# Filler matmuls that keep TensorE clocked up through its waits, the last two fold products pulled forward, and two side jobs moved one attention unit later

A Trainium2 kernel in raw Bass, reviewed for correctness before it was run.

## The reference

~~~python
import numpy as np
import jax
import jax.numpy as jnp
def _softmax(x, axis=-1):
    return jax.nn.softmax(x, axis=axis)
def _gelu(x):
    return jax.nn.gelu(x, approximate=True)
def _silu(x):
    return jax.nn.silu(x)
def _sigmoid(x):
    return jax.nn.sigmoid(x)
def _layernorm(x, axis=-1, eps=1e-05):
    m = jnp.mean(x, axis=axis, keepdims=True)
    v = jnp.var(x, axis=axis, keepdims=True)
    return (x - m) / jnp.sqrt(v + eps)
def _scatter_add(tgt, idx, src, axis=0):
    return tgt.at[idx].add(src)
def _segment_sum(src, seg, n):
    return jax.ops.segment_sum(src, seg, n)
kernel_name = 'mk_conv_attn_hybrid_d2_conv_nchw256_r2_5ba38e'
def setup_inputs(seed: int=0):
    np.random.seed(seed)
    _w = jnp.asarray
    def _rec_inputs():
        import jax
        import jax.numpy as jnp
        _gk = jax.random.key(seed)
        x = -0.0005207 + 1.001 * jax.random.normal(jax.random.fold_in(_gk, 1), (2, 128, 32, 32), jnp.float32)
        return x
    x = _rec_inputs()
    def _L0_conv_setup():
        import jax, jax.numpy as jnp
        import numpy as np
        KS = 7
        P = 3
        EPS = 1e-05
        def _unfold(xp, H, W, ks):
            i = jnp.arange(H)[:, None, None, None] + jnp.arange(ks)[None, None, :, None]
            j = jnp.arange(W)[None, :, None, None] + jnp.arange(ks)[None, None, None, :]
            return xp[:, :, i, j]
        key = jax.random.key(seed)
        ks = jax.random.split(key, 9)
        B, Cin, Cout, H, W = (2, 128, 128, 32, 32)
        s = 1.0 / np.sqrt(Cin)
        return {'x': jax.random.normal(ks[0], (B, Cin, H, W), dtype=jnp.float32), 'wq': jax.random.normal(ks[1], (Cout, Cin), dtype=jnp.float32) * s, 'bq': jax.random.normal(ks[2], (Cout,), dtype=jnp.float32) * 0.01, 'wk': jax.random.normal(ks[3], (Cout, Cin), dtype=jnp.float32) * s, 'bk': jax.random.normal(ks[4], (Cout,), dtype=jnp.float32) * 0.01, 'wv': jax.random.normal(ks[5], (Cout, Cin), dtype=jnp.float32) * s, 'bv': jax.random.normal(ks[6], (Cout,), dtype=jnp.float32) * 0.01, 'gamma': jnp.ones((Cout,), dtype=jnp.float32), 'beta': jnp.zeros((Cout,), dtype=jnp.float32)}
    _L0_conv_all = _L0_conv_setup()
    _L0_conv_in = {k: v for k, v in _L0_conv_all.items() if k in ('wq', 'bq', 'wk', 'bk', 'wv', 'bv', 'gamma', 'beta')}
    del _L0_conv_all
    def _L1_attn_setup():
        import jax, jax.numpy as jnp
        import numpy as np
        B, N, D, H = (4, 512, 128, 8)
        key = jax.random.key(seed)
        k1, k2, k3 = jax.random.split(key, 3)
        x = jax.random.normal(k1, (B, N, D), dtype=jnp.float32)
        Wqkv = jax.random.normal(k2, (D, 3 * D * H), dtype=jnp.float32) * 0.02
        bqkv = jnp.zeros((3 * D * H,), dtype=jnp.float32)
        W0 = jax.random.normal(k3, (D * H, D), dtype=jnp.float32) * 0.02
        b0 = jnp.zeros((D,), dtype=jnp.float32)
        return {'x': x, 'Wqkv': Wqkv, 'bqkv': bqkv, 'W0': W0, 'b0': b0}
    _L1_attn_all = _L1_attn_setup()
    _L1_attn_in = {k: v for k, v in _L1_attn_all.items() if k in ('Wqkv', 'bqkv', 'W0', 'b0')}
    del _L1_attn_all
    def _L1_ffn_setup():
        import math
        import jax, jax.numpy as jnp
        import numpy as np
        CAPACITY_FACTOR = 1.25
        TOP_K = 2
        LN_EPS = 1e-05
        def _layer_norm(x, gamma, beta):
            mu = jnp.mean(x, axis=-1, keepdims=True)
            var = jnp.var(x, axis=-1, keepdims=True)
            return (x - mu) * jax.lax.rsqrt(var + LN_EPS) * gamma + beta
        key = jax.random.key(seed)
        ks = jax.random.split(key, 4)
        B, S, D, F, E = (8, 2048, 128, 256, 8)
        x = jax.random.normal(ks[0], (B, S, D), dtype=jnp.float32)
        Wr = jax.random.normal(ks[1], (D, E), dtype=jnp.float32) / np.sqrt(D)
        br = jnp.zeros((E,), jnp.float32)
        W1 = jax.random.normal(ks[2], (E, D, F), dtype=jnp.float32) / np.sqrt(D)
        b1 = jnp.zeros((E, F), jnp.float32)
        W2 = jax.random.normal(ks[3], (E, F, D), dtype=jnp.float32) / np.sqrt(F)
        b2 = jnp.zeros((E, D), jnp.float32)
        gamma = jnp.ones((D,), jnp.float32)
        beta = jnp.zeros((D,), jnp.float32)
        return {'x': x, 'Wr': Wr, 'br': br, 'W1': W1, 'b1': b1, 'W2': W2, 'b2': b2, 'gamma': gamma, 'beta': beta}
    _L1_ffn_all = _L1_ffn_setup()
    _L1_ffn_in = {k: v for k, v in _L1_ffn_all.items() if k in ('Wr', 'br', 'W1', 'b1', 'W2', 'b2', 'gamma', 'beta')}
    del _L1_ffn_all
    return {'x': x, 'L0_conv_wq': _L0_conv_in['wq'], 'L0_conv_bq': _L0_conv_in['bq'], 'L0_conv_wk': _L0_conv_in['wk'], 'L0_conv_bk': _L0_conv_in['bk'], 'L0_conv_wv': _L0_conv_in['wv'], 'L0_conv_bv': _L0_conv_in['bv'], 'L0_conv_gamma': _L0_conv_in['gamma'], 'L0_conv_beta': _L0_conv_in['beta'], 'L1_attn_Wqkv': _L1_attn_in['Wqkv'], 'L1_attn_bqkv': _L1_attn_in['bqkv'], 'L1_attn_W0': _L1_attn_in['W0'], 'L1_attn_b0': _L1_attn_in['b0'], 'L1_ffn_Wr': _L1_ffn_in['Wr'], 'L1_ffn_br': _L1_ffn_in['br'], 'L1_ffn_W1': _L1_ffn_in['W1'], 'L1_ffn_b1': _L1_ffn_in['b1'], 'L1_ffn_W2': _L1_ffn_in['W2'], 'L1_ffn_b2': _L1_ffn_in['b2'], 'L1_ffn_gamma': _L1_ffn_in['gamma'], 'L1_ffn_beta': _L1_ffn_in['beta']}
def reference(x, L0_conv_wq, L0_conv_bq, L0_conv_wk, L0_conv_bk, L0_conv_wv, L0_conv_bv, L0_conv_gamma, L0_conv_beta, L1_attn_Wqkv, L1_attn_bqkv, L1_attn_W0, L1_attn_b0, L1_ffn_Wr, L1_ffn_br, L1_ffn_W1, L1_ffn_b1, L1_ffn_W2, L1_ffn_b2, L1_ffn_gamma, L1_ffn_beta):
    import jax
    import jax.numpy as jnp
    def _L0_conv_ref(x, wq, bq, wk, bk, wv, bv, gamma, beta):
        import jax, jax.numpy as jnp
        import numpy as np
        KS = 7
        P = 3
        EPS = 1e-05
        def _unfold(xp, H, W, ks):
            i = jnp.arange(H)[:, None, None, None] + jnp.arange(ks)[None, None, :, None]
            j = jnp.arange(W)[None, :, None, None] + jnp.arange(ks)[None, None, None, :]
            return xp[:, :, i, j]
        B, Cin, H, W = x.shape
        C = wq.shape[0]
        k2 = KS * KS
        q = jnp.einsum('bchw,oc->bohw', x, wq) + bq[None, :, None, None]
        k = jnp.einsum('bchw,oc->bohw', x, wk) + bk[None, :, None, None]
        v = jnp.einsum('bchw,oc->bohw', x, wv) + bv[None, :, None, None]
        pad = ((0, 0), (0, 0), (P, P), (P, P))
        kp = jnp.pad(k, pad)
        vp = jnp.pad(v, pad)
        ku = _unfold(kp, H, W, KS).reshape(B, C, k2, H, W)
        vu = _unfold(vp, H, W, KS).reshape(B, C, k2, H, W)
        frac = jnp.einsum('bchw,bcphw->bhwp', q, ku)
        frac = jnp.where(frac != 0, frac, -jnp.inf)
        attn = jax.nn.softmax(frac, axis=-1)
        out = jnp.einsum('bhwp,bcphw->bchw', attn, vu)
        mean = out.mean(axis=(0, 2, 3), keepdims=True)
        var = out.var(axis=(0, 2, 3), keepdims=True)
        out = (out - mean) * jax.lax.rsqrt(var + EPS)
        out = out * gamma[None, :, None, None] + beta[None, :, None, None]
        return jax.nn.relu(out)
    def _L1_attn_ref(x, Wqkv, bqkv, W0, b0):
        import jax, jax.numpy as jnp
        import numpy as np
        B, N, D, H = (4, 512, 128, 8)
        b, n, d = x.shape
        h = Wqkv.shape[1] // (3 * d)
        qkv = x @ Wqkv + bqkv
        q, k, v = jnp.reshape(qkv, (3, b, n, d, h))
        score = jnp.einsum('bnqh,btqh->bnth', q, k) * d ** (-0.5)
        attn = jax.nn.softmax(score, axis=1)
        av = jnp.einsum('bnnh,bnqh->bnqh', attn, v)
        out = av.reshape(b, n, d * h) @ W0 + b0
        return out
    def _L1_ffn_ref(x, Wr, br, W1, b1, W2, b2, gamma, beta):
        import math
        import jax, jax.numpy as jnp
        import numpy as np
        CAPACITY_FACTOR = 1.25
        TOP_K = 2
        LN_EPS = 1e-05
        def _layer_norm(x, gamma, beta):
            mu = jnp.mean(x, axis=-1, keepdims=True)
            var = jnp.var(x, axis=-1, keepdims=True)
            return (x - mu) * jax.lax.rsqrt(var + LN_EPS) * gamma + beta
        B, S, D = x.shape
        E = Wr.shape[1]
        N = B * S
        K = TOP_K
        logits = jnp.mean(x, axis=1) @ Wr + br
        routing_weights = jax.nn.softmax(logits, axis=-1)
        capacity = float(math.ceil(N * CAPACITY_FACTOR / E))
        expected_loads = routing_weights.sum(axis=0) * (N / B)
        scale = jnp.where(expected_loads > capacity, capacity / expected_loads, 1.0)
        routing_weights = jax.nn.softmax(routing_weights * scale, axis=-1)
        rw_tok = jnp.broadcast_to(routing_weights[:, None, :], (B, S, E)).reshape(N, E)
        top_w, top_i = jax.lax.top_k(rw_tok, K)
        top_w = jax.nn.softmax(top_w, axis=-1)
        xf = x.reshape(N, D)
        h = jax.nn.gelu(jnp.einsum('nd,edf->enf', xf, W1) + b1[:, None, :], approximate=False)
        y = jnp.einsum('enf,efd->end', h, W2) + b2[:, None, :]
        w_dense = jnp.zeros((N, E), x.dtype).at[jnp.arange(N)[:, None], top_i].add(top_w)
        out = jnp.einsum('ne,end->nd', w_dense, y).reshape(B, S, D)
        out = _layer_norm(out + x, gamma, beta)
        return out
    def _gn(v, G=32, eps=1e-05):
        B_, C_, H_, W_ = v.shape
        g = v.reshape(B_, G, C_ // G, H_, W_)
        m = jnp.mean(g, axis=(2, 3, 4), keepdims=True)
        s = jnp.var(g, axis=(2, 3, 4), keepdims=True)
        return ((g - m) / jnp.sqrt(s + eps)).reshape(v.shape)
    def _ln_c(v, eps=1e-06):
        m = jnp.mean(v, axis=1, keepdims=True)
        s = jnp.var(v, axis=1, keepdims=True)
        return (v - m) / jnp.sqrt(s + eps)
    def _ln_t(v, eps=1e-05):
        m = jnp.mean(v, axis=-1, keepdims=True)
        s = jnp.var(v, axis=-1, keepdims=True)
        return (v - m) / jnp.sqrt(s + eps)
    def _to_tokens(v):
        B_, C_, H_, W_ = v.shape
        return v.reshape(B_, C_, H_ * W_).transpose(0, 2, 1)
    def _from_tokens(t, like):
        B_, C_, H_, W_ = like.shape
        return t.transpose(0, 2, 1).reshape(B_, C_, H_, W_)
    x = x + _L0_conv_ref(_gn(x), L0_conv_wq, L0_conv_bq, L0_conv_wk, L0_conv_bk, L0_conv_wv, L0_conv_bv, L0_conv_gamma, L0_conv_beta)
    t = _to_tokens(x)
    t = t + _L1_attn_ref(_ln_t(t), L1_attn_Wqkv, L1_attn_bqkv, L1_attn_W0, L1_attn_b0)
    t = t + _L1_ffn_ref(_ln_t(t), L1_ffn_Wr, L1_ffn_br, L1_ffn_W1, L1_ffn_b1, L1_ffn_W2, L1_ffn_b2, L1_ffn_gamma, L1_ffn_beta)
    x = _from_tokens(t, x)
    return x
_drawn_inputs = setup_inputs
def setup_inputs(seed=0):
    import zlib
    import numpy as np
    out = dict(_drawn_inputs(seed))
    spreads = {'L0_conv_gamma': (1.0, 0.2),
     'L0_conv_beta': (0.0, 0.1),
     'L1_attn_bqkv': (0.0, 2.0),
     'L1_attn_b0': (0.0, 0.269),
     'L1_ffn_br': (0.0, 0.8),
     'L1_ffn_b1': (0.0, 0.397),
     'L1_ffn_b2': (0.0, 0.27),
     'L1_ffn_gamma': (1.0, 0.2),
     'L1_ffn_beta': (0.0, 0.447)}
    factors = {'L0_conv_bq': 3.374,
     'L0_conv_bk': 200.0,
     'L0_conv_bv': 200.0,
     'L1_attn_Wqkv': 64.0,
     'L1_attn_W0': 64.0}
    for name, (base, spread) in spreads.items():
        noise = np.random.default_rng([zlib.crc32(name.encode()), seed]).standard_normal(out[name].shape)
        drawn = base * np.exp(spread * noise) if base else spread * noise
        out[name] = jnp.asarray(drawn.astype(out[name].dtype))
    for name, factor in factors.items():
        out[name] = (out[name] * factor).astype(out[name].dtype)
    return out
~~~

## The kernel before

This version passed the check below.

Parts that the change does not touch are left out, as marked.

~~~python
from contextlib import ExitStack
import concourse.bass as bass
from concourse import mybir
F32 = mybir.dt.float32
BF16 = mybir.dt.bfloat16
F32R = mybir.dt.float32r
U32 = mybir.dt.uint32
ALU = mybir.AluOpType
ACT = mybir.ActivationFunctionType
AX_X = mybir.AxisListType.X
P = 128
NEG = -1.0e30
BIG = 3.0e38
BAND_KEYS = 362
def build(nc, t):
    x_in, out = t["x"], t["out"]
    B, C, H, W = x_in.shape
    HW = H * W
    N = B * HW
    assert C == P and W == 32 and B == 2
    GN_SIZE = C // 32
    BAND = BAND_KEYS
    KEYS = 3 * P
    BLOCKS = HW // P
    RUN = 16
    LINES = HW // RUN
    SHEARED = HW + RUN * RUN
    BUFS = 4
    D = C
    HEADS = t["L1_attn_Wqkv"].shape[1] // (3 * D)
    GROUP_AT = [0]
    for r in range(3):
        GROUP_AT.append(GROUP_AT[-1] + (HW - r + 2) // 3)
    SCORE_SCALE = float(D) ** -0.5
    TILES = HW // P
    PER_IMAGE = TILES
    E = t["L1_ffn_Wr"].shape[1]
    FF = t["L1_ffn_W1"].shape[2]
    FC = FF // P
    TOPK = 2
    CAPACITY = float(-(-N * 1.25 // E))
# ... lines 42 to 54 left out
    with ctx:
        def sb(name, shape, dt=F32):
            return ctx.enter_context(nc.sbuf_tensor(name, shape, dt))
        def sem(name):
            return ctx.enter_context(nc.semaphore(name))
        ps = ctx.enter_context(nc.psum_tensor("ps", [P, 8 * 512], F32))
        def bank(n, lo=0, hi=512, rows=P):
            return ps[0:rows, n * 512 + lo:n * 512 + hi]
        def slot(n, lo=0, hi=1024):
            return ps[:, n * 1024 + lo:n * 1024 + hi]
        ident = sb("ident", [P, P])
        ident_b = sb("ident_b", [P, P], BF16)
        ones = sb("ones", [P, P])
        mean_w = sb("mean_w", [P, P])
        group_w = sb("group_w", [P, P])
        apart_w = sb("apart_w", [P, P])
        head_sel = sb("head_sel", [9 * HEADS, HEADS, P], BF16)
        x = sb("x", [P, N])
        conv_wT = sb("conv_wT", [P, 3, C])
        conv_ws = sb("conv_ws", [P, 2, 3, C])
        conv_b = sb("conv_b", [P, 3, 2])
        NVEC = 8
        NROWS = NVEC + E * FC + E
        NCOLS = NROWS + 3 * HEADS
        cols = sb("cols", [P, NCOLS])
        VEC = {n: cols[:, i:i + 1] for i, n in enumerate(
# ... lines 81 to 94 left out
        with ExitStack() as conv_only:
            conv_k_hi, conv_k_lo = (
                conv_only.enter_context(nc.sbuf_tensor(n, [P, 2, HW], F32R)) for n in ("conv_k_hi", "conv_k_lo"))
# ... lines 98 to 104 left out
        ROWS = N // P
# ... lines 106 to 112 left out
        with ExitStack() as early:
            probs = early.enter_context(nc.sbuf_tensor("probs", [P, BUFS, KEYS], F32))
            probsT = early.enter_context(nc.sbuf_tensor("probsT", [P, BUFS, KEYS], F32))
            conv_q_hi = early.enter_context(nc.sbuf_tensor("conv_q_hi", [P, N], F32R))
            conv_q_lo = early.enter_context(nc.sbuf_tensor("conv_q_lo", [P, N], F32R))
        with ExitStack() as middle:
            kT_hi, kT_lo, qT_hi, qT_lo = (
                middle.enter_context(nc.sbuf_tensor(n, [P, 2, HW], F32R)) for n in ("kT_hi", "kT_lo", "qT_hi", "qT_lo"))
        with ExitStack() as values_phase:
            t1, _, xs = (values_phase.enter_context(nc.sbuf_tensor(n, shape, F32)) for n, shape in (
# ... lines 123 to 132 left out
        with ExitStack() as key_input:
            xk = key_input.enter_context(nc.sbuf_tensor("xk", [P, 2, HW], F32))
        fold = sb("fold", [P, HEADS, 3, D])
        with ExitStack() as conv_mask:
            band = conv_mask.enter_context(nc.sbuf_tensor("band_sb", [P, PER_IMAGE, BAND], BF16))
            wvT = conv_mask.enter_context(nc.sbuf_tensor("wvT", [P, HEADS, 3, C], F32))
# ... lines 139 to 154 left out
        FOLD_BANKS = 3 * HEADS // 4
        FOLD_AT = (6, 7, 1, 2, 6, 7)
        VB_BANK = 0
# ... lines 158 to 165 left out
        b2s = sb("b2s", [P, 2, TOPK])
        hid = conv_o[:, :].rearrange("p (n f c) -> p n f c", n=2, f=FC)
        tokens_out = xv[:, :, :].rearrange("p b n -> p (b n)")
        xq_in, xk_in = ([sem(f"{n}_landed{b}") for b in range(2)] for n in ("xq", "xk"))
        x_in_sem = sem("x_landed")
        mask_in = sem("mask_landed")
        conv_w_in, cols_in, wqkv_in, wvT_in, w0_in, ffn_in = (sem(n) for n in (
            "conv_w_landed", "cols_landed", "wqkv_landed", "wvT_landed", "w0_landed", "ffn_landed"))
        out_sem = sem("out_stored")
        consts, ident_made = sem("consts"), sem("ident_made")
        pool_step, dve_step = sem("pool_step"), sem("dve_step")
        gn_stats, gn_apart, gn_square, gn_var, gn_root, gn_rstd = (sem(n) for n in (
            "gn_stats", "gn_apart", "gn_square", "gn_var", "gn_root", "gn_rstd"))
        ws_ready = [sem(f"ws_ready{b}") for b in range(2)]
        cb_ps, cb_sb = (sem(n) for n in ("cb_ps", "cb_sb"))
        k_ps, k_sb, k_lo_sb, q_ps, q_sb, q_lo_sb, v_ps, v_sb = (sem(n) for n in (
            "k_ps", "k_sb", "k_lo_sb", "q_ps", "q_sb", "q_lo_sb", "v_ps", "v_sb"))
        zeroed, folded = sem("zeroed"), sem("folded")
        cs_ps, cg_sb, cm_sb, ce_sb, cr_sb, cn_sb, ct_ps, ct_sb, co_ps, cx_sb = (
            sem(n) for n in ("cs_ps", "cg_sb", "cm_sb", "ce_sb", "cr_sb", "cn_sb", "ct_ps", "ct_sb", "co_ps", "cx_sb"))
        bn_stats, bn_root = (sem(n) for n in ("bn_stats", "bn_root"))
        bn_aff, bn_relu, bn_scaled, x1_ready = (sem(n) for n in ("bn_aff", "bn_relu", "bn_scaled", "x1_ready"))
        f_m_ps, f_m_sb = (sem(n) for n in ("fold_m_ps", "fold_m_sb"))
        vb3_ready, norm_consts = sem("vb3_ready"), sem("norm_consts")
        vb_ps, vb_sb, vbT_ps, vbT_sb = (sem(n) for n in ("vb_ps", "vb_sb", "vbT_ps", "vbT_sb"))
        def ln_sems(k):
            return {n: sem(f"ln{k}_{n}") for n in (
                "mean", "centred", "square", "var", "sqrt", "rstd", "spread", "out")}
        LN = [ln_sems(k) for k in range(3)]
        k_hi, k_split, q_hi, q_full, q_split = (sem(n) for n in ("k_hi", "k_split", "q_hi", "q_full", "q_split"))
        job_ps, exp_done, tile_maxed = (sem(n) for n in ("job_ps", "exp_done", "tile_maxed"))
        bq_ready = sem("bq_ready")
# ... lines 198 to 207 left out
        LN_PARTS = [((0, 1), (2, 3)), ((0, 1), (2, 3)), ((0, 1, 2), (3,))]
        CONV_TILES = N // P
        LAG_T, LAG_V = 2, 3
        CONV_STEPS = CONV_TILES + LAG_V
        CHUNKS = HW // 512
# ... lines 213 to 222 left out
        FIRST_JOBS = (("k", 0), ("q", 0), ("k", 1))
        STEP_JOB = {0: ("v", 0), 1: ("q", 1), 2: ("v", 1), 4: ("k", 2), 5: ("q", 2), 6: ("k", 3), 7: ("v", 2),
                    9: ("q", 3), 10: ("v", 3)}
        STEP_OF = {job: s for s, job in STEP_JOB.items()}
        JOB_BANK = dict(zip(FIRST_JOBS, (6, 7, 5))) | {job: 6 + n % 2 for n, job in enumerate(STEP_JOB.values())}
        PREVIOUS_IN_BANK = dict(zip(STEP_JOB.values(), FIRST_JOBS[:2] + tuple(STEP_JOB.values())))
# ... lines 229 to 232 left out
        THIRDS = ((0, 22, 0), (22, 43, 2), (43, 64, 1))
        UNITS = 2 * HEADS
        SLOTS = 4
        def unit(u):
            return u // HEADS, u % HEADS
        def unit_jobs(u):
            jobs = []
            for n in range(TILES):
                if n == 1 and u + 1 < UNITS:
                    jobs += [("keys", u + 1, 0), ("queries", u + 1, 0)]
                for kind, at in EXTRA_AT.items():
                    if at == (u, n):
                        jobs.append((kind, 0, 0))
                jobs.append(("score", u, n))
            return jobs
        EXTRA_AT = {"spread": (0, 4), "biases": (1, 4), "turned": (HEADS + 1, 4)}
        JOBS = [("queries", 0, 0), ("keys", 0, 0)] + [job for u in range(UNITS) for job in unit_jobs(u)]
        JOB_AT = {job: g for g, job in enumerate(JOBS)}
        def job_slot(job):
            return JOB_AT[job] % SLOTS
        SUMS_SLOT = (3, 2)
        block = ctx.enter_context(nc.Block())
        @block.sync
        def _(sp):
            for b in range(2):
                sp.dma_start(xq[:, b * HW:(b + 1) * HW], t["x_queries"][:, b, :]).then_inc(xq_in[b], 16)
                sp.dma_start(xk[:, b, :], t["x_keys"][:, b, :]).then_inc(xk_in[b], 16)
            sp.wait_ge(xq_in[1], 16)
            sp.dma_start(wqkv[:, :, :, :], t["qkv_weights"]).then_inc(wqkv_in, 16)
            sp.dma_start(wvT[:, :, :, :], t["qkv_weights_T"]).then_inc(wvT_in, 16)
# ... lines 263 to 278 left out
        def _(pool):
            g = nc.gpsimd
            count = [0]
            def step(inst):
                inst.then_inc(pool_step, 1)
                count[0] += 1
                pool.wait_ge(pool_step, count[0])
            g.memset(norm_eps[:, :], 1e-5).then_inc(norm_consts, 1)
            step(g.memset(ident[:, :], 0.0))
# ... lines 288 to 323 left out
            g.tensor_scalar(bqkv_q[:, :, :], bqkv[:, :, :], SCORE_SCALE, None, ALU.mult).then_inc(bq_ready, 1)
            pool.wait_ge(bn_aff, 1)
            pool.wait_ge(folded, 2)
            for lo, hi, _ in THIRDS:
# ... lines 328 to 333 left out
                pool.wait_ge(vb3_ready, 3 * part + 3)
                if rest is not None:
                    step(g.tensor_tensor(rest[:, :, :], src[:, :, :], vb3[:, :, part, 0, :], ALU.subtract))
            def queries_remainder(u):
                pool.wait_ge(q_full, 3 * u + 3)
                g.tensor_tensor(qT_lo[:, u % 2, :], queries_full, qT_hi[:, u % 2, :].bitcast(F32), ALU.subtract)\
                    .then_inc(q_split, 1)
            for u in range(UNITS):
                queries_remainder(u)
                if u == 1:
                    pool.wait_ge(LN[0]["out"], 4)
                    for image in range(2):
                        for lo, hi, _, tok in groups(2, image):
                            g.tensor_copy(xv[:, image, lo:hi], xn[:, tok:tok + hi - lo]).then_inc(xv_ready, 1)
            for c in range(4):
                pool.wait_ge(xn_hi_ready, c + 1)
                at = slice(c * 512, (c + 1) * 512)
                g.tensor_tensor(xn_lo[:, at], xn[:, at], xn_hi[:, at].bitcast(F32), ALU.subtract)\
                    .then_inc(xn_lo_ready, 1)
            pool.wait_ge(idx_ready, 2)
            pool.wait_ge(xs_used, UNITS)
            for b in range(2):
# ... lines 356 to 364 left out
        def _(act):
# ... lines 366 to 408 left out
            for s in range(CONV_STEPS):
# ... lines 410 to 432 left out
                if s == CONV_TILES:
                    load_table(ACT.Sqrt)
            def take_folded(n):
                act.wait_ge(f_m_ps, n + 1)
                a.copy(fold_flat[:, n * 512:(n + 1) * 512], bank(FOLD_AT[n])).then_inc(f_m_sb, 1)
            take_folded(0)
            take_folded(1)
            act.wait_ge(bn_stats, 1)
            a.activation(st[:, 26:27], st[:, 25:26], ACT.Sqrt, bias=norm_eps[:, :]).then_inc(bn_root, 1)
            act.wait_ge(bn_aff, 1)
            act.wait_ge(folded, 2)
            for lo, hi, _ in THIRDS:
                third = conv_e[:, 0, lo * RUN:hi * RUN]
                a.activation(third, third, ACT.Relu, scale=st[:, 30:31], bias=st[:, 31:32]).then_inc(bn_relu, 1)
            take_folded(2)
            take_folded(3)
            def square(k, c):
                act.wait_ge(LN[k]["centred"], c + 1)
                a.activation(squares[:, c * 512:(c + 1) * 512], centred[:, c * 512:(c + 1) * 512],
                             ACT.Square).then_inc(LN[k]["square"], 1)
            def root(k, n, var_bank):
                act.wait_ge(LN[k]["var"], n + 1)
                a.activation(rstd[:, n, :], bank(var_bank, 0, P, rows=ROWS), ACT.Sqrt, bias=norm_eps[0:ROWS, :])\
                    .then_inc(LN[k]["sqrt"], 1)
            act.wait_ge(norm_consts, 3)
            square(0, 0)
# ... lines 459 to 465 left out
            def evacuate_keys(u):
                b, h = unit(u)
                act.wait_ge(job_ps, JOB_AT["keys", u, 0] + 1)
                for lo, hi, j, _ in groups(1, b):
                    a.activation(kT_hi[:, u % 2, lo:hi], slot(job_slot(("keys", u, 0)), lo, hi), ACT.Identity,
                                 bias=bqkv[:, j, h:h + 1]).then_inc(k_hi, 1)
            def evacuate_queries(u):
                b, h = unit(u)
# ... lines 474 to 478 left out
                for dst, signal in ((qT_hi[:, u % 2, :], q_hi), (queries_full, q_full)):
                    for lo, hi, j, _ in groups(0, b):
                        a.activation(dst[:, lo:hi], slot(job_slot(("queries", u, 0)), lo, hi), ACT.Identity,
                                     bias=bqkv_q[:, j, h:h + 1], scale=SCORE_SCALE).then_inc(signal, 1)
            def exponential(u, n):
                col = u * TILES + n
# ... lines 485 to 492 left out
                a.activation(a_all[:, at], a_rest[:, at], ACT.Exp).then_inc(a_exp, 1)
            def take_turned(b, n):
                if b:
                    act.wait_ge(aT_ps, 1)
                else:
                    act.wait_ge(job_ps, JOB_AT["turned", 0, 0] + 1)
                a.copy(aT[:, b, :], bank(n, rows=9 * HEADS).bitcast(BF16)[:, 0:HW]).then_inc(aT_sb, 1)
            evacuate_queries(0)
            evacuate_keys(0)
            take_folded(4)
            take_folded(5)
            for u in range(UNITS):
                for n in range(TILES):
                    if n == 0 and u + 1 < UNITS:
                        evacuate_keys(u + 1)
                    if n == 1 and u + 1 < UNITS:
                        evacuate_queries(u + 1)
                    exponential(u, n)
                    if (u, n) == (HEADS, 4):
                        weights_exponential(0)
                    if (u, n) == EXTRA_AT["turned"]:
                        take_turned(0, 2 * job_slot(("turned", 0, 0)))
            weights_exponential(1)
            take_turned(1, 2 * SUMS_SLOT[1])
# ... lines 517 to 537 left out
            for n, (src, e_at, col) in enumerate((
                    (bank(2, 0, 2 * E).rearrange("p (b e) -> p b e", b=2), 2, 0), (rt[:, 5, :, :], 6, 3))):
                act.wait_ge(r_in, n + 1)
                for b in range(2):
                    a.activation(rt[:, e_at, b, :], src[:, b, :], ACT.Exp, bias=rs_[:, col, b:b + 1],
                                 accum_out=rs_[:, col + 1, b:b + 1]).then_inc(r_exp, 1)
            act.wait_ge(r_in, 3)
            a.activation(rs_[:, 8, :], rs_[:, 7, :], ACT.Exp).then_inc(r_exp, 1)
            load_table(ACT.Gelu)
            def gelu(n):
# ... lines 548 to 555 left out
                for f in range(FC):
                    act.wait_ge(h_full, 2 * n + f + 1)
                    if n >= 2:
                        act.wait_ge(y_ps, n - 1)
                    a.copy(hid_hi[:, n % 2, f, :], hid[:, n % 2, f, :]).then_inc(h_sb, 1)
            for n in range(8):
                gelu(n)
                if n in (5, 7):
                    square(2, (n - 5) // 2)
            load_table(ACT.Sqrt)
            square(2, 2)
            root(2, 0, 0)
            square(2, 3)
            root(2, 1, 6)
        @block.tensor
        def _(pe):
            mm = nc.tensor.matmul
            pe.wait_ge(ident_made, 1)
            pe.wait_ge(consts, 4)
            def group_apart(b):
                pe.wait_ge(gn_stats, b + 1)
                mm(bank(5 - 2 * b, 1, 2), apart_w[:, :], st[:, 4 + 2 * b:5 + 2 * b], start=True, stop=True)
                mm(bank(5 - 2 * b, 0, 1), group_w[:, :], st[:, 4 + 2 * b:5 + 2 * b], start=True, stop=True)
                mm(bank(3 + b, 2, 3), group_w[:, :], st[:, 5 + 2 * b:6 + 2 * b], start=True, stop=False)\
                    .then_inc(gn_apart, 1)
            def group_variance(b):
                pe.wait_ge(gn_square, b + 1)
                mm(bank(3 + b, 2, 3), group_w[:, :], st[:, 16 + b:17 + b], start=False, stop=True)\
                    .then_inc(gn_var, 1)
            def mean_shift(b, j):
                mm(shift_at(b, j), conv_ws[:, b, j, :], st[:, 18 + b:19 + b],
                   start=True, stop=True).then_inc(cb_ps, 1)
            group_apart(0)
            group_variance(0)
            pe.wait_ge(conv_w_in, 16)
            def project_job(kind, c):
                to = JOB_BANK[kind, c]
                if kind == "v":
                    b, lo = of_chunk(c)
                    for k in range(4):
                        last = mm(bank(to, k * P, (k + 1) * P), xk[:, b, lo + k * P:lo + (k + 1) * P],
                                  conv_ws[:, b, 2, :], start=True, stop=True)
                    last.then_inc(v_ps, 1)
                elif kind == "k":
                    b, lo = of_chunk(c)
                    mm(bank(to), conv_ws[:, b, 1, :], xk[:, b, lo:lo + 512], start=True, stop=True)\
                        .then_inc(k_ps, 1)
                else:
                    mm(bank(to), conv_ws[:, c // 2, 0, :], xq[:, c * 512:(c + 1) * 512], start=True, stop=True)\
                        .then_inc(q_ps, 1)
            def taken(kind, c):
# ... lines 607 to 619 left out
            def step_job(s):
# ... lines 621 to 623 left out
                if STEP_JOB[s] == ("k", CHUNKS):
                    pe.wait_ge(ws_ready[1], 2)
                    pe.wait_ge(xk_in[1], 16)
                    pe.wait_ge(xq_in[1], 16)
                project_job(*STEP_JOB[s])
            pe.wait_ge(mask_in, 16)
# ... lines 630 to 683 left out
            for h in range(HEADS):
                last = mm(bank(VB_BANK, 3 * h, 3 * h + 3), w0[:, h, :], bqkv[:, :, h], start=True, stop=True)
            last.then_inc(vb_ps, 1)
            def fold_products(n):
                if n >= 4:
                    pe.wait_ge(f_m_sb, n - 3)
                for m in range(4 * n, 4 * n + 4):
                    last = mm(bank(FOLD_AT[n], m % 4 * D, (m % 4 + 1) * D), wvT[:, m // 3, m % 3, :], w0[:, m // 3, :],
                              start=True, stop=True)
                last.then_inc(f_m_ps, 1)
            pe.wait_ge(wvT_in, 16)
            for job in (("q", 2 * CHUNKS - 1), ("v", 2 * CHUNKS - 1)):
                taken(*job)
            for n in range(4):
                fold_products(n)
            def channel_means(k, c, source, name, n):
                mm(bank(n), mean_w[:, :], source[:, c * 512:(c + 1) * 512], start=True, stop=True)\
                    .then_inc(LN[k][name], 1)
            def variances(k, part, n, c):
                chunks = LN_PARTS[k][part]
                pe.wait_ge(LN[k]["square"], c + 1)
                for i in range(4 * c, 4 * c + 4):
                    last = mm(bank(n, 0, P, rows=ROWS), mean_window[:, ROWS - 1 - i:2 * ROWS - 1 - i],
                              squares[:, i * P:(i + 1) * P], start=i == 4 * chunks[0],
                              stop=i == 4 * chunks[-1] + 3)
                if c == chunks[-1]:
                    last.then_inc(LN[k]["var"], 1)
            def spread(k, c, n):
                part = [c in chunks for chunks in LN_PARTS[k]].index(True)
                pe.wait_ge(LN[k]["rstd"], part + 1)
                for i in range(4 * c, 4 * c + 4):
                    last = mm(bank(n, i % 4 * P, (i % 4 + 1) * P), row_sel[:, i, :], rstd[:, part, :],
                              start=True, stop=True)
                last.then_inc(LN[k]["spread"], 1)
            pe.wait_ge(norm_consts, 3)
            pe.wait_ge(cx_sb, CONV_TILES)
            pe.wait_ge(x1_ready, 3)
            channel_means(0, 0, x1, "mean", 3)
            channel_means(0, 1, x1, "mean", 4)
            pe.wait_ge(x1_ready, 6)
            channel_means(0, 2, x1, "mean", 5)
            pe.wait_ge(f_m_sb, 1)
            channel_means(0, 3, x1, "mean", 6)
            pe.wait_ge(f_m_sb, 2)
            variances(0, 0, 7, 0)
            variances(0, 0, 7, 1)
            pe.wait_ge(vb_sb, 1)
            variances(0, 1, 0, 2)
            variances(0, 1, 0, 3)
            pe.wait_ge(LN[0]["centred"], 2)
            spread(0, 0, 3)
            spread(0, 1, 4)
            pe.wait_ge(LN[0]["sqrt"], 2)
            def slot_free(g):
                if g < SLOTS:
                    return
                kind, u, n = JOBS[g - SLOTS]
                if kind == "score":
                    pe.wait_ge(exp_done, u * TILES + n + 1)
                elif kind == "keys":
                    pe.wait_ge(k_split, u + 1)
                elif kind == "queries":
                    pe.wait_ge(q_full, 3 * u + 3)
                elif kind == "spread":
                    pe.wait_ge(LN[0]["out"], 4)
                elif kind == "biases":
# ... lines 750 to 760 left out
            def scores(u, tile):
# ... lines 762 to 773 left out
                last.then_inc(job_ps, 1)
            def turn(b, n, signal):
                pe.wait_ge(a3_ready, 3 * b + 3)
                tgt = bank(n, rows=9 * HEADS).bitcast(BF16)
                for i in range(TILES):
                    last = nc.tensor.transpose(tgt[:, i * P:(i + 1) * P],
                                               a3[:, b * TILES + i, :, :, :].rearrange("p q a h -> p (q a h)"),
                                               ident_b[:, :])
                last.then_inc(signal, 1)
            def spread_rest(n):
                pe.wait_ge(LN[0]["rstd"], 2)
                for i in range(8, 16):
                    last = mm(bank(n + i // 4 - 2, i % 4 * P, (i % 4 + 1) * P), row_sel[:, i, :], rstd[:, 1, :],
                              start=True, stop=True)
                last.then_inc(job_ps, 1)
            def turn_biases(n):
# ... lines 790 to 793 left out
                last.then_inc(job_ps, 1)
            pe.wait_ge(wqkv_in, 16)
            pe.wait_ge(LN[0]["out"], 1)
            pe.wait_ge(f_m_sb, 3)
            project("queries", 0)
            pe.wait_ge(LN[0]["out"], 2)
            pe.wait_ge(f_m_sb, 4)
            project("keys", 0)
            pe.wait_ge(LN[0]["centred"], 4)
            fold_products(4)
            fold_products(5)
            for g, (kind, u, n) in enumerate(JOBS):
                if g < 2:
                    continue
                if g == SLOTS - 1:
                    pe.wait_ge(f_m_sb, FOLD_BANKS)
                if kind == "score":
                    scores(u, n)
                elif kind == "spread":
                    slot_free(g)
                    spread_rest(2 * (g % SLOTS))
                elif kind == "biases":
                    slot_free(g)
                    turn_biases(2 * (g % SLOTS))
                elif kind == "turned":
                    slot_free(JOB_AT[kind, u, n])
                    turn(0, 2 * job_slot((kind, u, n)), job_ps)
                else:
                    project(kind, u)
            def value_biases(b):
                opened = set()
                for at, n, j, _ in segments(2, b):
                    first = at // 512 not in opened
                    opened.add(at // 512)
                    mm(slot(SUMS_SLOT[b], at, at + n), vbT[:, j, :], aT[:, b, at:at + n], start=first, stop=False,
                       skip_group_check=True)
            def broadcast(u):
                b, h = unit(u)
# ... lines 832 to 851 left out
            for u in range(UNITS):
# ... lines 853 to 863 left out
                    pe.wait_ge(t1_ready, 3)
                    channel_means(1, 0, t1, "mean", 6)
                    channel_means(1, 1, t1, "mean", 7)
                if u == 14:
                    pe.wait_ge(LN[1]["centred"], 2)
                    variances(1, 0, 6, 0)
                    variances(1, 0, 6, 1)
            spread(1, 0, 6)
            spread(1, 1, 7)
            pe.wait_ge(t1_ready, 6)
            channel_means(1, 2, t1, "mean", 4)
            channel_means(1, 3, t1, "mean", 5)
            variances(1, 1, 0, 2)
            variances(1, 1, 0, 3)
            spread(1, 2, 1)
            spread(1, 3, 3)
            pe.wait_ge(ffn_in, 64)
            for c in range(4):
                pe.wait_ge(mb_ready, c + 1)
                b = c // 2
                mm(bank(2, b * E, (b + 1) * E), mbb[:, c, :], wr[:, :], start=c % 2 == 0, stop=False)
                if c % 2:
                    last = mm(bank(2, b * E, (b + 1) * E), ones[0:1, :], br[:, :], start=False, stop=True)
            last.then_inc(lg_ps, 1)
            def hidden(n):
                b, half, k = n // 4, n // 2 % 2, n % 2
                pe.wait_ge(w1_ready, 2 * (b * TOPK + k) + 2)
                pe.wait_ge(xn_lo_ready, n // 2 + 1)
                if n >= 2:
                    pe.wait_ge(h_full, 2 * n - 2)
                at = slice((n // 2) * 512, (n // 2 + 1) * 512)
                for f in range(FC):
                    of = slice(f * P, (f + 1) * P)
                    tgt = bank(2 * (n % 2) + f)
                    mm(tgt, w1_hi[:, b, k, of], xn_hi[:, at], start=True, stop=False)
                    mm(tgt, w1_hi[:, b, k, of], xn_lo[:, at], start=False, stop=False)
                    mm(tgt, w1_lo[:, b, k, of], xn_hi[:, at], start=False, stop=True).then_inc(h_ps, 1)
            def outputs(n):
                b, half, k = n // 4, n // 2 % 2, n % 2
                c = n // 2
                pe.wait_ge(h_sb, 2 * n + 2)
                pe.wait_ge(h_lo, 2 * n + 2)
                pe.wait_ge(w2_ready, 4 * (b * TOPK + k) + 4)
# ... lines 907 to 913 left out
                              stop=(k == 1 and f == FC - 1))
                last.then_inc(y_ps, 1)
            def last_means(c):
                pe.wait_ge(u_ready, c + 1)
                if c >= 2:
                    pe.wait_ge(LN[2]["centred"], c - 1)
                channel_means(2, c, tokens_out, "mean", 6 + c % 2)
            hidden(0)
            hidden(1)
            for n in range(8):
                outputs(n)
                if n + 2 < 8:
                    hidden(n + 2)
                if n in (2, 4, 6):
                    last_means(n // 2 - 1)
                if n == 6:
                    variances(2, 0, 0, 0)
                    variances(2, 0, 0, 1)
            variances(2, 0, 0, 2)
            last_means(3)
            for c in range(3):
                spread(2, c, 1 + c)
            pe.wait_ge(u_ready, 4)
            variances(2, 1, 6, 3)
            spread(2, 3, 4)
        @block.vector
        def _(dve):
            v = nc.vector
            count = [0]
            def step(inst):
                inst.then_inc(dve_step, 1)
                count[0] += 1
                dve.wait_ge(dve_step, count[0])
            def image_stats(b):
                dve.wait_ge(xq_in[b], 16)
                for half in range(2):
                    at = b * HW + half * 512
                    v.bn_stats(bn6[:, 2 * b + half, :], xq[:, at:at + 512]).then_inc(dve_step, 1)
                count[0] += 2
                dve.wait_ge(dve_step, count[0])
                v.bn_aggr(st[:, 4 + 2 * b:6 + 2 * b], bn6[:, 2 * b:2 * b + 2, :]).then_inc(gn_stats, 1)
            def image_rstd(b):
                dve.wait_ge(gn_var, b + 1)
# ... lines 957 to 1051 left out
            channel_stats(1, 0, 256, 16)
            dve.wait_ge(dve_step, count[0])
            v.bn_aggr(st[:, 24:26], bn6[:, :, :]).then_inc(bn_stats, 1)
            dve.wait_ge(bn_stats, 1)
            step(v.tensor_scalar(st[:, 27:28], st[:, 24:25], -1.0, None, ALU.mult))
            dve.wait_ge(bn_root, 1)
            step(v.reciprocal(st[:, 28:29], st[:, 26:27]))
            step(v.tensor_tensor(st[:, 30:31], st[:, 28:29], VEC["L0_conv_gamma"], ALU.mult))
            v.scalar_tensor_tensor(st[:, 31:32], st[:, 30:31], st[:, 27:28], VEC["L0_conv_beta"], ALU.mult, ALU.add)\
                .then_inc(bn_aff, 1)
            dve.wait_ge(vb_ps, 1)
            v.tensor_copy(vb[:, :, :], bank(VB_BANK, 0, 3 * HEADS).rearrange("p (h j) -> p j h", j=3)).then_inc(vb_sb, 1)
            dve.wait_ge(x_in_sem, 16)
            for b in range(2):
                for n, (lo, hi, first) in enumerate(THIRDS):
# ... lines 1067 to 1069 left out
                    if b == 0:
                        dve.wait_ge(bn_relu, n + 1)
                        inst = v.tensor_tensor(x1_at, x_at, third, ALU.add)
                    else:
# ... lines 1074 to 1080 left out
            def reciprocals(k, n):
                dve.wait_ge(LN[k]["sqrt"], n + 1)
                v.reciprocal(rstd[:, n, :], rstd[:, n, :]).then_inc(LN[k]["rstd"], 1)
            def normalise(k, c, spread_bank, out_to, sums=None):
                dve.wait_ge(LN[k]["spread"], c + 1)
                at = slice(c * 512, (c + 1) * 512)
                if sums is None:
# ... lines 1088 to 1098 left out
            def turned_biases(n):
                dve.wait_ge(job_ps, JOB_AT["biases", 0, 0] + 1)
                v.tensor_copy(vbT[:, :, :], bank(n, rows=9 * HEADS).bitcast(BF16)[:, 0:3 * P]
                              .rearrange("k (j p) -> k j p", j=3)).then_inc(vbT_sb, 1)
            def keys_remainder(u):
                b, h = unit(u)
                dve.wait_ge(k_hi, 3 * u + 3)
                for lo, hi, j, _ in groups(1, b):
                    inst = v.scalar_tensor_tensor(kT_lo[:, u % 2, lo:hi], slot(job_slot(("keys", u, 0)), lo, hi),
# ... lines 1108 to 1145 left out
            for u in range(UNITS):
                for n in range(TILES):
# ... lines 1148 to 1150 left out
                    if (u, n) == EXTRA_AT["spread"]:
                        dve.wait_ge(job_ps, JOB_AT["spread", 0, 0] + 1)
                        place = 2 * job_slot(("spread", 0, 0))
                        for c in (2, 3):
# ... lines 1155 to 1214 left out
            def softmax_input(src, col):
                v.tensor_reduce(rs_[:, col, :], src, AX_X, ALU.max, negate=True).then_inc(r_in, 1)
            def softmax_output(n, e_at, out_at, col):
                dve.wait_ge(r_exp, n)
                step(v.reciprocal(rs_[:, col + 1, :], rs_[:, col, :]))
                for b in range(2):
                    v.tensor_scalar(rt[:, out_at, b, :], rt[:, e_at, b, :], rs_[:, col + 1, b:b + 1], None,
                                    ALU.mult).then_inc(dve_step, 1)
                count[0] += 2
                dve.wait_ge(dve_step, count[0])
            dve.wait_ge(lg_ps, 1)
            softmax_input(bank(2, 0, 2 * E).rearrange("p (b e) -> p b e", b=2), 0)
# ... lines 1227 to 1233 left out
            count[0] += 2
            dve.wait_ge(dve_step, count[0])
            softmax_input(rt[:, 5, :, :], 3)
            softmax_output(4, 6, 7, 4)
            for b in range(2):
                v.max(rt[:, 8, b, :], rt[:, 7, b, :]).then_inc(dve_step, 1)
            count[0] += 2
            dve.wait_ge(dve_step, count[0])
            for b in range(2):
                v.max_index(top_i[:, b, :], rt[:, 8, b, :], rt[:, 7, b, :]).then_inc(idx_ready, 1)
            v.tensor_tensor(rs_[:, 7, :], rt[:, 8, :, 1], rt[:, 8, :, 0], ALU.subtract).then_inc(r_in, 1)
            dve.wait_ge(r_exp, 5)
            step(v.tensor_scalar(rs_[:, 9, :], rs_[:, 8, :], 1.0, None, ALU.add))
            step(v.reciprocal(rs_[:, 10, :], rs_[:, 9, :]))
            step(v.tensor_tensor(rs_[:, 11, :], rs_[:, 8, :], rs_[:, 10, :], ALU.mult))
            dve.wait_ge(t1_beta, 2)
            def second_layer(b):
# ... lines 1251 to 1264 left out
                step(v.tensor_tensor(b2sum[:, b:b + 1], b2s[:, b, 0:1], b2s[:, b, 1:2], ALU.add))
            dve.wait_ge(idx_ready, 2)
            second_layer(0)
            def finish(c):
# ... lines 1269 to 1272 left out
            def hidden_remainder(n):
                for f in range(FC):
                    dve.wait_ge(h_sb, 2 * n + f + 1)
                    if n >= 2:
                        dve.wait_ge(y_ps, n - 1)
# ... lines 1278 to 1303 left out
_INS = ["x", "L0_conv_wq", "L0_conv_bq", "L0_conv_wk", "L0_conv_bk", "L0_conv_wv", "L0_conv_bv",
# ... lines 1305 to 1307 left out
def kernel(**inputs):
# ... lines 1309 to 1314 left out
    for name in _INS:
        a = np.ascontiguousarray(inputs[name])
        arrays[f"in_{name}"] = a
        tensors[name] = nc.dram_tensor(f"in_{name}", a.shape, mybir.dt.from_np(a.dtype), kind="ExternalInput").ap()
    tensors["out"] = nc.dram_tensor("out_0", inputs["x"].shape, F32, kind="ExternalOutput").ap()
# ... lines 1320 to 1349 left out
    for name, a in layouts.items():
        arrays[f"laid_{name}"] = np.ascontiguousarray(a)
        tensors[name] = nc.dram_tensor(f"laid_{name}", a.shape, mybir.dt.from_np(a.dtype), kind="ExternalInput").ap()
# ... lines 1353 to 1356 left out
~~~

## The change

The change aims to stop TensorE from dropping to half clock while it waits on VectorE and ScalarE. A small bf16 `filler` tile of ones feeds dummy matmuls, issued by `keep_warm`, into PSUM banks that hold nothing live at that point. Fold products 4 and 5 move next to the first four, so that they fill the batch-norm wait instead of delaying the first attention unit. The late layer-norm spread and the bias turn move one unit later to shorten the start of the attention.

~~~diff
--- before.py
+++ after.py
@@ -64,8 +64,9 @@
             return ps[:, n * 1024 + lo:n * 1024 + hi]
         ident = sb("ident", [P, P])
         ident_b = sb("ident_b", [P, P], BF16)
         ones = sb("ones", [P, P])
+        filler = sb("filler", [P, 512], BF16)
         mean_w = sb("mean_w", [P, P])
         group_w = sb("group_w", [P, P])
         apart_w = sb("apart_w", [P, P])
         head_sel = sb("head_sel", [9 * HEADS, HEADS, P], BF16)
@@ -171,8 +172,9 @@
         mask_in = sem("mask_landed")
         conv_w_in, cols_in, wqkv_in, wvT_in, w0_in, ffn_in = (sem(n) for n in (
             "conv_w_landed", "cols_landed", "wqkv_landed", "wvT_landed", "w0_landed", "ffn_landed"))
         out_sem = sem("out_stored")
+        filler_made = sem("filler_made")
         consts, ident_made = sem("consts"), sem("ident_made")
         pool_step, dve_step = sem("pool_step"), sem("dve_step")
         gn_stats, gn_apart, gn_square, gn_var, gn_root, gn_rstd = (sem(n) for n in (
             "gn_stats", "gn_apart", "gn_square", "gn_var", "gn_root", "gn_rstd"))
@@ -244,9 +246,9 @@
                     if at == (u, n):
                         jobs.append((kind, 0, 0))
                 jobs.append(("score", u, n))
             return jobs
-        EXTRA_AT = {"spread": (0, 4), "biases": (1, 4), "turned": (HEADS + 1, 4)}
+        EXTRA_AT = {"spread": (1, 4), "biases": (2, 4), "turned": (HEADS + 1, 4)}
         JOBS = [("queries", 0, 0), ("keys", 0, 0)] + [job for u in range(UNITS) for job in unit_jobs(u)]
         JOB_AT = {job: g for g, job in enumerate(JOBS)}
         def job_slot(job):
             return JOB_AT[job] % SLOTS
@@ -339,9 +341,9 @@
                 g.tensor_tensor(qT_lo[:, u % 2, :], queries_full, qT_hi[:, u % 2, :].bitcast(F32), ALU.subtract)\
                     .then_inc(q_split, 1)
             for u in range(UNITS):
                 queries_remainder(u)
-                if u == 1:
+                if u == 2:
                     pool.wait_ge(LN[0]["out"], 4)
                     for image in range(2):
                         for lo, hi, _, tok in groups(2, image):
                             g.tensor_copy(xv[:, image, lo:hi], xn[:, tok:tok + hi - lo]).then_inc(xv_ready, 1)
@@ -443,10 +445,10 @@
             act.wait_ge(folded, 2)
             for lo, hi, _ in THIRDS:
                 third = conv_e[:, 0, lo * RUN:hi * RUN]
                 a.activation(third, third, ACT.Relu, scale=st[:, 30:31], bias=st[:, 31:32]).then_inc(bn_relu, 1)
-            take_folded(2)
-            take_folded(3)
+            for n in range(2, FOLD_BANKS):
+                take_folded(n)
             def square(k, c):
                 act.wait_ge(LN[k]["centred"], c + 1)
                 a.activation(squares[:, c * 512:(c + 1) * 512], centred[:, c * 512:(c + 1) * 512],
                              ACT.Square).then_inc(LN[k]["square"], 1)
@@ -498,10 +500,8 @@
                     act.wait_ge(job_ps, JOB_AT["turned", 0, 0] + 1)
                 a.copy(aT[:, b, :], bank(n, rows=9 * HEADS).bitcast(BF16)[:, 0:HW]).then_inc(aT_sb, 1)
             evacuate_queries(0)
             evacuate_keys(0)
-            take_folded(4)
-            take_folded(5)
             for u in range(UNITS):
                 for n in range(TILES):
                     if n == 0 and u + 1 < UNITS:
                         evacuate_keys(u + 1)
@@ -569,8 +569,15 @@
             root(2, 1, 6)
         @block.tensor
         def _(pe):
             mm = nc.tensor.matmul
+            def keep_warm(n, count):
+                for _ in range(count):
+                    mm(bank(n), filler[:, 0:P], filler[:, :], start=True, stop=True)
+            pe.wait_ge(filler_made, 1)
+            keep_warm(7, 12)
+            pe.wait_ge(xq_in[0], 16)
+            keep_warm(7, 3)
             pe.wait_ge(ident_made, 1)
             pe.wait_ge(consts, 4)
             def group_apart(b):
                 pe.wait_ge(gn_stats, b + 1)
@@ -585,9 +592,11 @@
             def mean_shift(b, j):
                 mm(shift_at(b, j), conv_ws[:, b, j, :], st[:, 18 + b:19 + b],
                    start=True, stop=True).then_inc(cb_ps, 1)
             group_apart(0)
+            keep_warm(7, 1)
             group_variance(0)
+            keep_warm(7, 2)
             pe.wait_ge(conv_w_in, 16)
             def project_job(kind, c):
                 to = JOB_BANK[kind, c]
                 if kind == "v":
@@ -693,10 +702,13 @@
                 last.then_inc(f_m_ps, 1)
             pe.wait_ge(wvT_in, 16)
             for job in (("q", 2 * CHUNKS - 1), ("v", 2 * CHUNKS - 1)):
                 taken(*job)
-            for n in range(4):
+            for n in range(FOLD_BANKS):
                 fold_products(n)
+            for signal, count, times in ((bn_root, 1, 3), (bn_aff, 1, 3), (bn_relu, 1, 3), (bn_relu, 2, 2)):
+                pe.wait_ge(signal, count)
+                keep_warm(5, times)
             def channel_means(k, c, source, name, n):
                 mm(bank(n), mean_w[:, :], source[:, c * 512:(c + 1) * 512], start=True, stop=True)\
                     .then_inc(LN[k][name], 1)
             def variances(k, part, n, c):
@@ -721,11 +733,11 @@
             channel_means(0, 0, x1, "mean", 3)
             channel_means(0, 1, x1, "mean", 4)
             pe.wait_ge(x1_ready, 6)
             channel_means(0, 2, x1, "mean", 5)
-            pe.wait_ge(f_m_sb, 1)
+            pe.wait_ge(f_m_sb, 5)
             channel_means(0, 3, x1, "mean", 6)
-            pe.wait_ge(f_m_sb, 2)
+            pe.wait_ge(f_m_sb, 6)
             variances(0, 0, 7, 0)
             variances(0, 0, 7, 1)
             pe.wait_ge(vb_sb, 1)
             variances(0, 1, 0, 2)
@@ -799,15 +811,16 @@
             pe.wait_ge(LN[0]["out"], 2)
             pe.wait_ge(f_m_sb, 4)
             project("keys", 0)
             pe.wait_ge(LN[0]["centred"], 4)
-            fold_products(4)
-            fold_products(5)
+            keep_warm(5, 3)
+            pe.wait_ge(q_full, 2)
+            keep_warm(5, 5)
+            pe.wait_ge(k_hi, 2)
+            keep_warm(5, 7)
             for g, (kind, u, n) in enumerate(JOBS):
                 if g < 2:
                     continue
-                if g == SLOTS - 1:
-                    pe.wait_ge(f_m_sb, FOLD_BANKS)
                 if kind == "score":
                     scores(u, n)
                 elif kind == "spread":
                     slot_free(g)
@@ -869,23 +882,30 @@
                     variances(1, 0, 6, 0)
                     variances(1, 0, 6, 1)
             spread(1, 0, 6)
             spread(1, 1, 7)
+            keep_warm(2, 4)
             pe.wait_ge(t1_ready, 6)
             channel_means(1, 2, t1, "mean", 4)
             channel_means(1, 3, t1, "mean", 5)
             variances(1, 1, 0, 2)
             variances(1, 1, 0, 3)
+            keep_warm(2, 5)
             spread(1, 2, 1)
             spread(1, 3, 3)
+            keep_warm(0, 6)
             pe.wait_ge(ffn_in, 64)
             for c in range(4):
                 pe.wait_ge(mb_ready, c + 1)
                 b = c // 2
                 mm(bank(2, b * E, (b + 1) * E), mbb[:, c, :], wr[:, :], start=c % 2 == 0, stop=False)
                 if c % 2:
                     last = mm(bank(2, b * E, (b + 1) * E), ones[0:1, :], br[:, :], start=False, stop=True)
             last.then_inc(lg_ps, 1)
+            keep_warm(0, 4)
+            for signal, count, times in ((r_exp, 2, 6), (r_in, 2, 4), (r_exp, 4, 4), (idx_ready, 2, 6)):
+                pe.wait_ge(signal, count)
+                keep_warm(0, times)
             def hidden(n):
                 b, half, k = n // 4, n // 2 % 2, n % 2
                 pe.wait_ge(w1_ready, 2 * (b * TOPK + k) + 2)
                 pe.wait_ge(xn_lo_ready, n // 2 + 1)
@@ -919,8 +939,11 @@
                     pe.wait_ge(LN[2]["centred"], c - 1)
                 channel_means(2, c, tokens_out, "mean", 6 + c % 2)
             hidden(0)
             hidden(1)
+            keep_warm(7, 8)
+            pe.wait_ge(h_sb, 1)
+            keep_warm(7, 4)
             for n in range(8):
                 outputs(n)
                 if n + 2 < 8:
                     hidden(n + 2)
@@ -930,12 +953,16 @@
                     variances(2, 0, 0, 0)
                     variances(2, 0, 0, 1)
             variances(2, 0, 0, 2)
             last_means(3)
+            keep_warm(0, 3)
             for c in range(3):
                 spread(2, c, 1 + c)
             pe.wait_ge(u_ready, 4)
             variances(2, 1, 6, 3)
+            keep_warm(5, 4)
+            pe.wait_ge(LN[2]["sqrt"], 2)
+            keep_warm(5, 4)
             spread(2, 3, 4)
         @block.vector
         def _(dve):
             v = nc.vector
@@ -943,8 +970,9 @@
             def step(inst):
                 inst.then_inc(dve_step, 1)
                 count[0] += 1
                 dve.wait_ge(dve_step, count[0])
+            v.memset(filler[:, :], 1.0).then_inc(filler_made, 1)
             def image_stats(b):
                 dve.wait_ge(xq_in[b], 16)
                 for half in range(2):
                     at = b * HW + half * 512
~~~

## The check

The check is the build for the chip, then a run in the instruction-level simulator with its race detector on. The run must end, and the outputs must be finite and agree with the reference within bounds. The ways it can end:

A. it passes
B. a data race: two accesses to the same memory (SBUF, PSUM or DRAM) that nothing orders, a PSUM bank conflict among them
C. a semaphore race: a wait that different increments can meet, or an increment or clear that is not ordered with a wait and can change what the wait sees
D. deadlock or hang: instructions wait on each other for ever, whether the build finds the cycle, the simulator stops, or the run times out
E. NaN or inf turns up in an output or on the way
F. wrong values: finite, but they differ from the reference by more than the check allows
G. a read of memory that was never written or still holds another tile's data, or an access out of bounds
H. the build refuses the kernel: no space, an operand or instruction that the hardware rules do not allow, or a check of the builder such as low-precision accumulation
I. the chip stops the program with an error

## The review, before the run

**Start, bank 7.** `filler` is written once by VectorE, and PE waits `filler_made` ≥ 1. Every filler in this section precedes job `("q", 0)`, the first job in bank 7. Group norm uses banks 3, 4 and 5. Safe.

**Fold products.** `FOLD_AT = (6, 7, 1, 2, 6, 7)`. Products 4 and 5 wait `f_m_sb` ≥ 1 and ≥ 2, which are the takes of banks 6 and 7. ScalarE makes those two takes before it waits on `bn_stats`, so there is no cycle. `channel_means(0, 3, …, 6)` now waits 5, and `variances(0, 0, 7, …)` waits 6. Both match the last reader of their bank. The `f_m_sb` wait dropped at `g == SLOTS - 1` is covered by these two.

**Batch-norm fillers, bank 5.** They run before the `cx_sb` wait. However, `bn_root` follows `bn_stats`, whose statistics need every convolution output, so the evacuations are ordered first through the data. Channel means reach bank 5 only later on the same engine.

**Before the scores, bank 5.** `LN[0]["centred"]` ≥ 4 has been waited, so the mean of chunk 2 has been read. `q_full` ≥ 2 and `k_hi` ≥ 2 come from ScalarE evacuating two projections that PE has already issued.

**Moved jobs.** `spread` lands at g = 18 (slot 2) and `biases` at g = 29 (slot 1). The slot users read `JOB_AT`. Pool copies `xv` after `queries_remainder(2)`. `queries` for unit 2 is issued at unit 1, tile 1, before `spread`, and unit 2's scores do not need Pool to get past the copy. This is the old pattern one unit later. Units below 8 take tokens under 1024, so chunks 2 and 3 are not needed early.

**Values phase and router.**
- Bank 2 is free once PE has consumed the last `xs`, and the logits overwrite it with `start=True`.
- `keep_warm(0, 6)` follows `spread(1, 2, 1)`, which waits `rstd` ≥ 2. ScalarE's root has therefore finished reading bank 0.
- `r_exp` reaches 2, 4 and 5, `r_in` reaches 3 and `idx_ready` reaches 2, so all the new waits can be met.
- Bank 7 before `outputs(0)` is clear, because `mb_ready` ≥ 4 needs all normalised chunks.

**Tail, bank 0: least trust.** The order on PE is `variances(2, 0, 0, 2)`, `last_means(3)`, `keep_warm(0, 3)`, `spread(2, c, 1 + c)`.

The variances of chunks 0 to 2 sit in bank 0, columns 0 to 127, rows 0 to 15. ScalarE reads them in `root(2, 0, 0)`, which waits only `LN[2]["var"]` ≥ 1. The filler overwrites the whole of bank 0 with `start=True`.

What could hold the filler until that read ends? `last_means(3)` waits `u_ready` ≥ 4 and `LN[2]["centred"]` ≥ 2. Neither names the root. The wait that does cover it, `pe.wait_ge(LN[k]["rstd"], part + 1)`, sits inside `spread`, after the filler.

The only escape is VectorE waiting `LN[2]["sqrt"]` before it raises `u_ready` to 4. That part of its program is not shown. It is unlikely: PE takes the chunk 3 mean before the spreads that need `rstd`.

The layer-norm 1 tail does this correctly. There bank 0 holds the variances, and `keep_warm(2, 5)` fills a different bank until `spread` has waited.

The Trainium skill's page "PSUM — Partial Sum Buffer" says that a TensorE write and a ScalarE read of one bank and quadrant must be kept apart by a semaphore. Lucky timing may leave the values right, but the pair stays unordered. If the filler wins, a variance becomes 128, which is finite.

**Last fillers, bank 5.** They follow `u_ready` ≥ 4, and `variances(2, 1, 6, 3)` is in bank 6. They look safe, with the output banks hidden.

**Space and numerics.** `filler` costs 1 KiB per partition, with the total not visible. It holds ones, so nothing non-finite arises.

A 17, B 70, C 2, D 4, E 1, F 3, G 1, H 2, I 0.

Forecast: B

## The result

The version failed with a data race.

~~~text
PsumBankConflict: PSUM bank conflict (core 0): Activation READ(ps) and the earlier PE WRITE(ps) both use PSUM bank 0, partitions 0-31, and nothing orders them: the earlier instruction is PE instruction #1549 and engine Activation is only synchronized with PE instructions through #1545. Two engines may not access one 2048-byte PSUM bank within the same 32-partition quadrant at the same time, reads included and whether or not their bytes overlap (here partitions 0-127 on PE and 0-15 on Activation): the bank is one single-ported RAM per partition and the hardware does not arbitrate. On trn2 the NEFF runs to completion and NRT reports TRAINIUM_NC_ERROR_TYPE_PSUM_COLLISION (NRT_EXEC_COMPLETED_WITH_ERR, code 1004), a colliding read can return corrupted data and a colliding Activation or DVE write is mostly dropped; measured for every pairing of a PE write, an Activation read or write and a DVE read or write in one block, clean across quadrants and across banks. Order the two with a semaphore wait, or put them on different banks. (neuron-cc's scheduler fences such pairs, in a pass concourse does not run; Tile serializes the accesses to each PSUM bank.)
Prior Instruction I-3192 :  PE Matmult out=[dt.float32@ps_set:[[4096, 128], [1, 512]]] in=[dt.bfloat16@filler_set:[[512, 128], [1, 512]], dt.bfloat16@filler_set:[[512, 128], [1, 128]]] start_tensor_calc=True stop_tensor_calc=True tile_size=(128, 128) tile_position=(0, 0) 
Current Instruction I-1155 : ACT Activation wait:S[ln2_var]>=1 out=[dt.float32@rstd_set:[[256, 16], [1, 128]]] in=[dt.float32@ps_set:[[4096, 16], [1, 128]], dt.float32@norm_eps_set:[[1, 16], [1, 1]], 1, 0] func=ActivationFunctionType.Sqrt  update:S[ln2_sqrt]++1
~~~

## The repair

A later version passed the same check. Against the failing version:

~~~diff
--- before.py
+++ after.py
@@ -948,19 +948,19 @@
                 if n + 2 < 8:
                     hidden(n + 2)
                 if n in (2, 4, 6):
                     last_means(n // 2 - 1)
                 if n == 6:
                     variances(2, 0, 0, 0)
                     variances(2, 0, 0, 1)
             variances(2, 0, 0, 2)
             last_means(3)
-            keep_warm(0, 3)
+            keep_warm(5, 3)
             for c in range(3):
                 spread(2, c, 1 + c)
             pe.wait_ge(u_ready, 4)
             variances(2, 1, 6, 3)
             keep_warm(5, 4)
             pe.wait_ge(LN[2]["sqrt"], 2)
             keep_warm(5, 4)
             spread(2, 3, 4)
         @block.vector
~~~

## Why

**The fault.** The change put fillers into PSUM bank 0 while ScalarE still had to read that bank. The PE order is:

- `variances(2, 0, 0, 2)`
- `last_means(3)`
- `keep_warm(0, 3)`
- `for c in range(3): spread(2, c, 1 + c)`

`LN_PARTS[2]` is `((0, 1, 2), (3,))`, so the first part is complete at chunk 2. Its last matmul then increments `LN[2]["var"]`, under `if c == chunks[-1]`. The variances lie in bank 0, rows 0–15 (`ROWS = N // P` = 2048 / 128 = 16), columns 0–127.

ScalarE reads them in `root(2, 0, 0)`, which waits `act.wait_ge(LN[k]["var"], n + 1)` with n = 0. This is the message's current instruction: a Sqrt with `wait:S[ln2_var]>=1`, reading 16 rows by 128 columns of `ps`.

That wait orders the root after the last variance matmul and after nothing later on PE. PE goes on through `last_means(3)`, which waits `u_ready` ≥ 4 and `LN[2]["centred"]` ≥ 2. Neither follows the root, since the checker found no ordering between the two instructions. The fillers then write all 128 partitions and all 512 columns of bank 0. The first wait shown that does follow the root is `pe.wait_ge(LN[k]["rstd"], part + 1)`, through `LN[2]["sqrt"]` and `reciprocals`. It stands inside `spread`, after the fillers.

**The message.** The prior instruction has `filler` as both operands and an output of `[4096, 128], [1, 512]`. That is a `keep_warm` matmul. The gap from #1545 to #1549 is four. If #1545 is the last variance matmul and waits are not counted, #1546 is the mean of chunk 3 and #1547–#1549 are the three fillers. If the two waits of `last_means` are counted, #1549 is the first filler. The text does not settle which, and both name the same call.

The bytes overlap as well as the bank. A filler leaves 128 × 1.0 × 1.0 = 128 in every element, so a late root would take the square root of 128 plus epsilon in place of the variance. The output values of the failing run are not shown.

**The repair.** One line changes: `keep_warm(0, 3)` becomes `keep_warm(5, 3)`. In the PE code after `variances(2, 0, 0, 2)`, nothing then writes bank 0. The mean goes to bank 7, the spreads to 1, 2, 3 and 4, the last variance to 6 and the fillers to 5. The root therefore has no later PE writer to race with. This is a cure, because the conflicting write is gone from the bank and no check has been weakened.

Bank 5 is accepted at this place by the passing run. The output banks and `finish` are in lines left out, so its last real reader cannot be quoted. `last_means(3)` has waited `u_ready` ≥ 4 just before.

**Lines with nothing to do with it.** The repaired version keeps every other `keep_warm`, the earlier fold products, the changed `f_m_sb` waits, the moved `EXTRA_AT` jobs and the `filler` memset, and it passes. Keeping bank 0 and placing the fillers after the spreads, which wait `rstd` ≥ 1, would also order the two; not run.

## On a chip

Yes, it could do harm on a chip. The Trainium skill's page "PSUM — Partial Sum Buffer" says that the hardware neither arbitrates nor stalls such a pair: it reports `PSUM_COLLISION`, ends with status 1004, and colliding reads mostly return wrong data. The code adds that, even without a collision, a filler that lands before the root replaces the variances with 128.

## The review in hindsight

The review forecast B and named the call, the bank and the reader. The deciding step was to list the tail of the PE program in order and ask "What could hold the filler until that read ends?" It then checked each wait between the variances and the fillers, and placed the one wait that covers the root inside `spread`, "after the filler".

It left one escape open, that VectorE might wait `LN[2]["sqrt"]` before it raises `u_ready` to 4, in lines that are left out, and judged it unlikely. The tool's "nothing orders them" closes that: no such wait comes before that increment.

The comparison with the layer-norm 1 tail was useful. There the fillers use bank 2 while bank 0 holds variances, and move to bank 0 only after `spread(1, 2, 1)`. The other new fillers that it called safe are all unchanged in the version that passed.

## What to carry to other kernels

A matmul that computes nothing useful still writes its PSUM bank, so treat it as a real writer. For each one, find the last access to that bank on each other engine, then find a wait that follows this access and stands before the filler in PE's own program. Check too that no unfinished sum is live in the bank, and that the next access from another engine waits for PE past the filler. A wait a few lines further down, or inside the next helper, does not protect it. A producer's own completion signal orders the reader after the producer, and says nothing about the next writer.
